# A change to a kernel

A Trainium2 kernel in raw Bass for eight cores. Each change is traced through the code before it is run; then its result is given, and at the end why.

## The inputs

From the reference program:

~~~python
kernel_name = 'mk_seq_preln_d1_jaxref_1024_e22fb6'
def setup_inputs(seed: int = 0):
    np.random.seed(seed)
    _w = jnp.asarray
    def _L0_attn_setup():
        import jax, jax.numpy as jnp
        import numpy as np
        import math
        D_MODEL, HEADS, KQ = (1024, 16, 64)
        B, S = (4, 2048)
        key = jax.random.key(seed)
        k0, k1, k2, k3, k4 = jax.random.split(key, 5)
        scale = D_MODEL ** (-0.5)
        return {'x_BSE': jax.random.normal(k0, (B, S, D_MODEL), dtype=jnp.float32), 'w_q': jax.random.normal(k1, (D_MODEL, HEADS, KQ), dtype=jnp.float32) * scale, 'w_k': jax.random.normal(k2, (D_MODEL, HEADS, KQ), dtype=jnp.float32) * scale, 'w_v': jax.random.normal(k3, (D_MODEL, HEADS, KQ), dtype=jnp.float32) * scale, 'w_o': jax.random.normal(k4, (D_MODEL, HEADS, KQ), dtype=jnp.float32) * scale}
    _L0_attn_in = _L0_attn_setup()
    def _L0_ffn_setup():
        import jax, jax.numpy as jnp
        import numpy as np
        N_HEADS = 4
        RAILS = 64
        RAIL_W = 16
        MULT = 4
        N_EMBD = RAILS * RAIL_W
        B, T = (4, 2048)
        key = jax.random.key(seed)
        k1, k2, k3, k4 = jax.random.split(key, 4)
        x = jax.random.normal(k1, (B, T, N_EMBD), dtype=jnp.float32)
        rail_maker = jax.random.normal(k2, (N_HEADS, RAILS, RAIL_W, RAIL_W), dtype=jnp.float32) * 0.02
        rail_up_proj = jax.random.normal(k3, (N_HEADS, RAILS, RAIL_W * MULT, RAIL_W), dtype=jnp.float32) * 0.02
        w_cproj = jax.random.normal(k4, (N_EMBD, N_EMBD * MULT * N_HEADS), dtype=jnp.float32) * 0.02
        return {'x': x, 'rail_maker': rail_maker, 'rail_up_proj': rail_up_proj, 'w_cproj': w_cproj}
    _L0_ffn_in = _L0_ffn_setup()
    _d = {
        "L0_attn_x_BSE": _L0_attn_in["x_BSE"],
        "L0_attn_w_q": _L0_attn_in["w_q"],
        "L0_attn_w_k": _L0_attn_in["w_k"],
        "L0_attn_w_v": _L0_attn_in["w_v"],
        "L0_attn_w_o": _L0_attn_in["w_o"],
        "L0_ffn_rail_maker": _L0_ffn_in["rail_maker"],
        "L0_ffn_rail_up_proj": _L0_ffn_in["rail_up_proj"],
        "L0_ffn_w_cproj": _L0_ffn_in["w_cproj"],
    }
    _x0 = _d["L0_attn_x_BSE"]
    _d["L0_attn_x_BSE"] = jax.random.normal(jax.random.fold_in(jax.random.key(seed), 1), (16, 2048, 1024), dtype=_x0.dtype)
    del _x0
    return _d
~~~

## The kernel

This version passes the check below. Parts that the changes do not touch are left out, as marked.

~~~python
import numpy as np
import ml_dtypes
import concourse.bass as bass
import concourse.mybir as mybir
from concourse.bass_utils import run_bass_kernel_spmd
F32 = mybir.dt.float32
BF16 = mybir.dt.bfloat16
AF = mybir.ActivationFunctionType
ALU = mybir.AluOpType
AX = mybir.AxisListType
S = 2048
E = 1024
NCH = 8
NPAIR = 8
MSHIFT = 60.0
STEPS = [(b, kt) for b in range(4) for kt in range(4 * b + 4)]
NST = len(STEPS)
NIT = NPAIR * NST
DIAG = [i for i, (b, kt) in enumerate(STEPS) if kt >= 4 * b]
BLOCK_END = {i: b for i, (b, kt) in enumerate(STEPS) if kt == 4 * b + 3}
NU = 64
UNITS = [(0, 0), (0, 1), (1, 0), (1, 1), (0, 2), (0, 3), (1, 2), (1, 3)]
UNITS += [(g, tt) for g in range(2, 16) for tt in range(4)]
FIRST = {g: UNITS.index((g, 0)) for g in range(16)}
LAST = {UNITS.index((g, 3)): g for g in range(16)}
SB = 16512
O_X = 0
O_R = (65536, 98304)
O_SL = (131072, 147456)
O_P = 163840
O_DN = 172032
O_W = 180224
O_STG = 188416
O_XC = 196608
O_MEAN = 204800
O_RS = 206848
O_CONST = 208896
UNIT_MM = {"K": 8, "Q": 8, "V": 32, "NK": 4, "NQ": 4, "NX": 1, "BC": 2, "RL": 16, "M": 8, "E": 8, "O": 8}
UNIT_COST = {"K": 4, "Q": 4, "V": 1.3, "NK": 2, "NQ": 2, "NX": 1, "BC": 1, "RL": 1, "M": 4, "E": 4, "O": 4}
def pair_units(s, p):
    names = ["K0", "Q0", "K1", "Q1", "K2", "Q2", "K3", "Q3", "V0", "NK0", "NQ0", "V1", "NX0", "V2", "V3", "BC0"]
    return [(nm[:-1], s, p, int(nm[-1])) for nm in names]
def plan(s):
    if s == 0:
        before = []
        names = ["K0", "Q0", "V0", "K1", "Q1", "K2", "Q2", "K3", "Q3", "NK0", "NQ0", "NX0"]
        for nm in names:
            before.append((nm[:-1], s, 0, int(nm[-1])))
        before.append(("BC", s, 0, 0))
    else:
        before = pair_units(s, 0)
    by_step = []
    for p in range(NPAIR - 1):
        us = pair_units(s, p + 1)
        if s == 0 and p == 0:
            us = [("V", 0, 0, i) for i in range(1, 4)] + us + [("RL", 0, 0, i) for i in range(8)]
        items = [(u, j) for u in us for j in range(UNIT_MM[u[0]])]
        total = sum(UNIT_COST[u[0]] for u, j in items)
        width = [512 - 128 * max(0, kt - 4 * b) for b, kt in STEPS]
        chunks = [[] for _ in STEPS]
        done, t, upto = 0.0, 0, width[0] / sum(width)
        for u, j in items:
            while done / total >= upto and t < NST - 1 and (j == 0 or u[0] not in ("NK", "NQ")):
                t += 1
                upto += width[t] / sum(width)
            chunks[t].append((u, j))
            done += UNIT_COST[u[0]]
        by_step += chunks
    own = [[] for _ in STEPS]
    for i in range(64):
        own[12 + i * 12 // 64].append((("O", s, 0, i // 8), i % 8))
        own[24 + i * 8 // 64].append((("O", s, 1, i // 8), i % 8))
    for i in range(32):
        own[32 + i * 8 // 32].append((("O", s, 2, i // 8), i % 8))
    own[35] += [(("M", s, 1, 0), j) for j in range(8)]
    own[38] += [(("E", s, 1, 0), j) for j in range(8)]
    by_step += own
    behind = [("O", s, 2, ec) for ec in range(4, 8)] + [("O", s, 3, ec) for ec in range(4)]
    behind += [("M", s, 1, 1)] + [("O", s, 3, ec) for ec in range(4, 8)] + [("E", s, 1, 1)]
    return before, by_step, behind
SUMS_BEFORE = {
    ("K", 0): [(k, sp, h) for sp in range(2) for h in range(2) for k in "ME"],
    ("Q", 0): [("M", 2, 0), ("E", 2, 0), ("M", 2, 1), ("E", 2, 1), ("M", 3, 0)],
    ("V", 0): [("E", 3, 0), ("M", 3, 1), ("E", 3, 1)],
}
PLAN = [plan(0), plan(1)]
UID = {}
for _s in range(2):
    _b, _st, _h = PLAN[_s]
    for _u in _b:
        UID[_u] = len(UID)
    for _c in _st:
        for _u, _j in _c:
            if _j == 0:
                UID[_u] = len(UID)
    for _u in _h:
        UID[_u] = len(UID)
NF = len(UID)
def ln_index(s, second, sp):
    return 4 * (2 * s + second) + sp - 4
FF_NORMS = [
    {0: (0, 1, 2), 2: (0, 1, 3), 8: (1, 0, 0), 14: (1, 0, 1), 20: (1, 0, 2), 26: (1, 0, 3)},
    {0: (1, 1, 2), 2: (1, 1, 3)},
]
LN_ORDER = [(s, second, sp) for s in range(2) for second in range(2) for sp in range(4)][4:]
LI = {}
for _s in range(2):
    for _k in sorted(FF_NORMS[_s]):
        LI[FF_NORMS[_s][_k]] = len(LI)
def build_program():
    nc = bass.Bass("TRN2", target_bir_lowering=False)
    xt = nc.dram_tensor("xt", [2, E, S], F32, kind="ExternalInput").ap()
    wqkv = nc.dram_tensor("wqkv", [NPAIR, 3, 128, 1024], F32, kind="ExternalInput").ap()
    wo = nc.dram_tensor("wo", [128, 8192], F32, kind="ExternalInput").ap()
    wcp = nc.dram_tensor("wcp", [16, 128, 8192], F32, kind="ExternalInput").ap()
    mkT = nc.dram_tensor("mkT", [128, 1024], F32, kind="ExternalInput").ap()
    upT = nc.dram_tensor("upT", [128, 4096], F32, kind="ExternalInput").ap()
    y = nc.dram_tensor("y", [2, E, S], F32, kind="ExternalOutput").ap()
    wcpb = nc.dram_tensor("wcpb", [16, 128, 8192], BF16, kind="Internal").ap()
    wob = nc.dram_tensor("wob", [128, 8192], BF16, kind="Internal").ap()
    railsd = nc.dram_tensor("railsd", [128, 4096], BF16, kind="Internal").ap()
# ... lines 122 to 141 left out
    def sb(name, shape, dt, off):
        return nc.alloc_sbuf_tensor_at(name, shape, dt, offset=SB + off)
    xbuf = sb("xbuf", [128, 16384], F32, O_X)
    lnt = [sb("ln1_0", [128, 16384], BF16, O_R[0]), sb("ln1_1", [128, 16384], BF16, O_R[1])]
# ... lines 146 to 155 left out
    ks = [sb("ks%d" % i, [128, 2048], BF16, O_SL[i] + 4096) for i in range(2)]
    vs = [sb("vs%d" % i, [128, 4096], BF16, O_SL[i] + 8192) for i in range(2)]
    wot = [sb("wot%d" % i, [128, 8192], BF16, O_SL[i]) for i in range(2)]
    wff = [sb("wff%d" % i, [128, 8192], BF16, O_SL[i]) for i in range(2)]
# ... lines 160 to 166 left out
    sq = {"K": sb("sqk", [128, 2048], BF16, O_XC), "Q": sb("sqq", [128, 2048], BF16, O_XC + 4096)}
# ... lines 168 to 186 left out
    psS = nc.alloc_psum_tensor("psS", [128, 2048], F32)
    psA = nc.alloc_psum_tensor("psA", [128, 1024], F32)
    psF = nc.alloc_psum_tensor("psF", [128, 1024], F32)
    def fbank(uid):
        return psF[:, 512 * (uid % 2):512 * (uid % 2) + 512]
    def cbank(n):
        b = n % 3
        return psF[:, 0:512] if b == 2 else psA[:, 512 * b:512 * b + 512]
    lbank = psF[:, 512:1024]
    from contextlib import ExitStack
    stack = ExitStack()
    def sem(name):
        return stack.enter_context(nc.semaphore(name))
# ... lines 200 to 204 left out
    rail_ld = sem("rail_ld")
# ... lines 206 to 208 left out
    w_in = {"K": sem("wk_in"), "Q": sem("wq_in"), "V": sem("wv_in")}
# ... lines 210 to 252 left out
    c_add = sem("c_add")
    def slot(s, p):
        return (s + p) % 2
    def wff_of(s, g):
        return wff[(slot(s, 7) + g) % 2]
    def ends(chunk):
        return [u for u, j in chunk if j == UNIT_MM[u[0]] - 1]
    def ln_src(key, c):
        s, second, sp = key
        if s == 1 and not second:
            return stg[c % 4][:]
        return xbuf[:, c * 2048 + sp * 512:c * 2048 + sp * 512 + 512]
    def ln_dst(key, c):
        s, second, sp = key
        t = ln2[s] if second else lnt[s]
        return t[:, c * 2048 + sp * 512:c * 2048 + sp * 512 + 512]
    def diag_index(T):
        return (T // NST) * len(DIAG) + DIAG.index(T % NST)
    def width(it):
        b, kt = STEPS[it % NST]
        return 512 - 128 * max(0, kt - 4 * b)
    def block_index(s, it):
        if 0 <= it < NIT and it % NST in BLOCK_END:
            return (s * NPAIR + it // NST) * 4 + BLOCK_END[it % NST]
        return None
    NV = 6
    def n_mean_bank(sp):
        return psS[:, 512 * sp:512 * sp + 512]
    def n_sqr_bank(sp):
        return psA[:, 512 * (sp % 2):512 * (sp % 2) + 512]
    def wait_unit_out(eng, u):
        eng.wait_ge(f_out[UID[u] % 2], UID[u] // 2 + 1)
    def wait_unit_mm(eng, u):
        eng.wait_ge(f_mm, UID[u] + 1)
    def wait_mean_mm(eng, key):
        if ("M",) + key in UID:
            wait_unit_mm(eng, ("M",) + key)
        else:
            eng.wait_ge(l_mm, 2 * LI[key] + 1)
    def wait_square_mm(eng, key):
        if ("E",) + key in UID:
            wait_unit_mm(eng, ("E",) + key)
        else:
            eng.wait_ge(l_mm, 2 * LI[key] + 2)
    def wait_var(eng, key):
        if ("E",) + key in UID:
            wait_unit_out(eng, ("E",) + key)
        else:
            eng.wait_ge(l_var, LI[key] + 1)
    def tensor(pe):
        def unit(u, j):
            kind, s, p, i = u
            uid = UID[u]
            ps = fbank(uid)
            n = s * NPAIR + p
            end = j == UNIT_MM[kind] - 1
            if j == 0:
# ... lines 310 to 319 left out
            if kind in ("K", "Q"):
                w = wk if kind == "K" else wq
                mm = pe.matmul(ps, w[:, 128 * j:128 * j + 128],
                               lnt[s][:, j * 2048 + i * 512:j * 2048 + i * 512 + 512],
                               start=(j == 0), stop=end)
            elif kind == "V":
                tt, c = divmod(j, 8)
                tok = c * 2048 + i * 512 + tt * 128
                mm = pe.matmul(ps[:, 128 * tt:128 * tt + 128], lnt[s][:, tok:tok + 128],
                               wv[:, 128 * c:128 * c + 128], start=(c == 0), stop=(c == 7))
            elif kind in ("NK", "NQ"):
                if j == 0:
                    pe.wait_ge(sq_ev, 8 * n + 7 + (kind == "NQ"))
                mm = pe.matmul(ps[32 * j:32 * j + 32, :], ind[:], sq[kind[1]][:, 512 * j:512 * j + 512],
                               start=True, stop=True, tile_position=(0, 32 * j))
            elif kind == "NX":
                pe.wait_ge(sp_ev, 2 * n + 2)
                mm = pe.matmul(ps[0:2, 0:8], grp[:, 4:6], spread[:], start=True, stop=True)
            elif kind == "BC":
                if j == 0:
                    pe.wait_ge(bd_ev, n + 1)
                mm = pe.matmul(ps[:, 4 * j:4 * j + 4], sel[:, 128 * j:128 * j + 128], bd[:, 0:4],
                               start=True, stop=True)
            elif kind == "RL":
# ... lines 344 to 346 left out
                G = 4 * i + g
                mm = pe.matmul(ps[32 * t:32 * t + 32, 128 * g:128 * g + 128],
                               mkb[32 * t:32 * t + 32, 32 * G:32 * G + 32],
                               upb[32 * t:32 * t + 32, 128 * G:128 * G + 128],
                               start=True, stop=True, tile_position=(32 * t, 32 * t))
            elif kind == "O":
                if i == 0 and j == 0:
                    pe.wait_ge(wo_in, 16 * (s + 1))
                    pe.wait_ge(avt_ev, (s * NPAIR + 7) * 4 + p + 1)
                mm = pe.matmul(ps, wot[1 - slot(s, 7)][:, 1024 * j + 128 * i:1024 * j + 128 * i + 128],
                               avt[s][:, j * 2048 + p * 512:j * 2048 + p * 512 + 512],
                               start=(j == 0), stop=end)
            else:
                k = ln_index(s, p, i)
                if kind == "M":
                    pe.wait_ge(ln_cast, 8 * k + j + 1)
                else:
                    pe.wait_ge(ln_sq, 8 * k + j + 1)
                mm = pe.matmul(ps, onesm[:], xc[:, 512 * j:512 * j + 512], start=(j == 0), stop=end)
            if end:
                mm.then_inc(f_mm, 1)
        def scores(s, it):
            p, t = divmod(it, NST)
            b, kt = STEPS[t]
            T = s * NIT + it
            w = width(it)
            sl = slot(s, p)
            if t == 0:
                wait_unit_out(pe, ("K", s, p, 3))
                wait_unit_out(pe, ("Q", s, p, 3))
            if it >= 2:
                pe.wait_ge(p_exp, T - 1)
            elif it == 0 and s == 1:
                pe.wait_ge(gelu, 2 * NU)
            for hh in range(2):
                mm = pe.matmul(
                    psS[:, (T % 2) * 1024 + 512 * hh + 512 - w:(T % 2) * 1024 + 512 * hh + 512],
                    ks[sl][64 * hh:64 * hh + 64, 128 * kt:128 * kt + 128],
                    qs[sl][64 * hh:64 * hh + 64, 512 * b + 512 - w:512 * b + 512],
                    start=True, stop=True)
            mm.then_inc(sc_mm, 1)
        def values(s, it):
            p, t = divmod(it, NST)
            b, kt = STEPS[t]
            T = s * NIT + it
            w = width(it)
            bi = (s * NPAIR + p) * 4 + b
            sl = slot(s, p)
            if s == 0 and p == 0:
                if kt == 4 * b:
                    wait_unit_out(pe, ("V", s, p, b))
            elif t == 0:
                wait_unit_out(pe, ("V", s, p, 3))
                wait_unit_out(pe, ("V", s, p, 2))
            if it == 0:
                pe.wait_ge(ones_set, 2 * (s + 1))
            if kt == 0 and bi > 0:
                pe.wait_ge(d_cp, bi)
                pe.wait_ge(n_cp, bi)
            if kt >= 4 * b:
                pe.wait_ge(p_mask, diag_index(T) + 1)
            elif it >= NIT - 2:
                pe.wait_ge(p_exp, T + 1)
            for hh in range(2):
                mm = pe.matmul(
                    psA[:, 512 * hh + 512 - w:512 * hh + 512],
                    vs[sl][:, 256 * kt + 128 * hh:256 * kt + 128 * hh + 128],
                    pt[T % 4][:, 512 * hh + 512 - w:512 * hh + 512],
                    start=(kt == 0), stop=(kt == 4 * b + 3))
            if kt == 4 * b + 3:
                mm.then_inc(av_blk, 1)
        def rail(s, u, h):
            g, tt = UNITS[u]
            G = 2 * g + h
            c = G % 8
            qn = (s * NU + u) * 2 + h
            if qn > s * 2 * NU:
                pe.wait_ge(gelu, qn)
            else:
                pe.wait_ge(p_exp, (s + 1) * NIT)
                pe.wait_ge(rail_ld, 16 * (s + 1))
# ... lines 428 to 435 left out
        def norm_sum(key, square):
            k = ln_index(*key)
            if square:
                pe.wait_ge(l_mean, LI[key] + 1)
            elif LI[key] > 0:
                pe.wait_ge(l_var, LI[key])
            for c in range(NCH):
                pe.wait_ge(ln_sq if square else ln_cast, 8 * k + c + 1)
                mm = pe.matmul(lbank, onesm[:], xc[:, 512 * c:512 * c + 512],
                               start=(c == 0), stop=(c == 7))
            mm.then_inc(l_mm, 1)
        def first_sums(kind, sp, h):
# ... lines 448 to 451 left out
            for c in range(4 * h, 4 * h + 4):
                if kind == "M":
                    mm = pe.matmul(n_mean_bank(sp), onesf[:],
                                   xbuf[:, c * 2048 + sp * 512:c * 2048 + sp * 512 + 512],
                                   start=(c == 0), stop=(c == 7))
                else:
                    if c % 2 == 0:
                        pe.wait_ge(n_sq, NCH * sp + c + 2)
                    mm = pe.matmul(n_sqr_bank(sp), onesm[:], nsq[sp % 2][:, 512 * c:512 * c + 512],
                                   start=(c == 0), stop=(c == 7))
            if h == 1:
                mm.then_inc(n_mean if kind == "M" else n_sqr, 1)
        pe.wait_ge(consts_in, 80)
        for s in range(2):
            before, by_step, behind = PLAN[s]
            if s == 1:
                pe.wait_ge(c_add, NU * NCH)
                pe.wait_ge(l_var, 6)
            else:
                pe.wait_ge(onesf_set, 1)
            for u in before:
# ... lines 473 to 477 left out
            for it in range(NIT + 2):
                if it < NIT:
                    scores(s, it)
                    for u, j in by_step[it]:
                        unit(u, j)
                if it >= 3 and STEPS[(it - 3) % NST][1] == 0:
                    values(s, it - 3)
                if it >= 2 and STEPS[(it - 2) % NST][1] != 0:
                    values(s, it - 2)
            for u in behind:
# ... lines 488 to 491 left out
                for j in range(UNIT_MM[u[0]]):
                    unit(u, j)
            pe.wait_ge(d_cp, (s + 1) * NPAIR * 4)
            pe.wait_ge(n_cp, (s + 1) * NPAIR * 4)
            for u in range(NU):
                g, tt = UNITS[u]
                if u == FIRST[g]:
                    pe.wait_ge(wff_in[(slot(s, 7) + g) % 2], 16 * (8 * s + g // 2 + 1))
                for ec in range(NCH):
                    if ec == 0 and u - 1 in FF_NORMS[s]:
# ... lines 502 to 522 left out
    def scalar(act):
        def cast(key, c):
            s, second, sp = key
            k = ln_index(*key)
            if c == 0:
                if k > 0:
                    wait_square_mm(act, LN_ORDER[k - 1])
                if second:
                    wait_unit_out(act, ("O", s, sp, 7))
                    wait_unit_out(act, ("O", s, sp, 6))
                elif s == 0:
                    act.wait_ge(x_in[sp], 32)
            act.copy(xc[:, 512 * c:512 * c + 512], ln_src(key, c)).then_inc(ln_cast, 1)
        def mean_out(key, ps, out):
            k = ln_index(*key)
            wait_mean_mm(act, key)
            if k > 0:
                act.wait_ge(ln_done, 8 * k)
            act.copy(mean[:], ps)
            act.activation(rs[:], ps, AF.Square).then_inc(out, 1)
        def rstd(key):
            k = ln_index(*key)
            wait_var(act, key)
            act.activation(rs[:], rs[:], AF.Ln, bias=crow[:, 0:1]).then_inc(ln_log, 1)
            act.wait_ge(ln_log, k + 1)
            act.activation(rs[:], rs[:], AF.Exp, scale=-0.5).then_inc(ln_rs, 1)
        def unit(u):
            kind, s, p, i = u
            uid = UID[u]
            if kind == "K":
                wait_unit_mm(act, u)
                act.copy(ks[slot(s, p)][:, 512 * i:512 * i + 512], fbank(uid)).then_inc(f_out[uid % 2], 1)
            elif kind == "M":
                mean_out((s, p, i), fbank(uid), f_out[uid % 2])
        def bound(s, p):
            n = s * NPAIR + p
            act.wait_ge(pr_ev, n + 1)
            act.activation(lpr[:], pr[:], AF.Ln).then_inc(lpr_ev, 1)
            act.wait_ge(lpr_ev, n + 1)
            act.activation(bd[:], lpr[:], AF.Exp, scale=0.5).then_inc(bd_ev, 1)
        def exps(s, it):
            p, t = divmod(it, NST)
            b, kt = STEPS[t]
            T = s * NIT + it
            w = width(it)
            n = s * NPAIR + p
            if t == 0:
                wait_unit_out(act, ("BC", s, p, 0))
            act.wait_ge(sc_mm, T + 1)
            for hh in range(2):
# ... lines 573 to 577 left out
        def den_out(bi):
            act.wait_ge(av_blk, bi + 1)
            if bi >= 2:
                act.wait_ge(avt_ev, bi - 1)
            act.copy(dt_[bi % 2][0:64, :], psA[64:128, 0:512])
            act.copy(dt_[bi % 2][64:128, :], psA[0:64, 512:1024]).then_inc(d_cp, 1)
        def gelus(s, u, h):
            qn = (s * NU + u) * 2 + h
            act.wait_ge(r_mm, qn + 1)
            if u == 1 and h == 0:
                act.wait_ge(avt_ev, (s + 1) * NPAIR * 4)
            act.activation(hT[u % 2][:, 2048 * h:2048 * h + 2048], psS[:], AF.Gelu).then_inc(gelu, 1)
        def first_squares(sp, h):
            act.wait_ge(x_in[2 * sp + h], 16)
            if sp >= 2 and h == 0:
                act.wait_ge(n_sqr, sp - 1)
            for c in range(4 * h, 4 * h + 4):
                xs = xbuf[:, c * 2048 + sp * 512:c * 2048 + sp * 512 + 512]
                act.activation(nsq[sp % 2][:, 512 * c:512 * c + 512], xs, AF.Square).then_inc(n_sq, 1)
        def first_mean(sp):
            act.wait_ge(n_mean, sp + 1)
            if sp >= 2:
                act.wait_ge(n_mul, NV * (sp - 1))
                act.wait_ge(n_mulg, (NCH - NV) * (sp - 1))
            act.activation(nrs[sp % 2][:], n_mean_bank(sp), AF.Square).then_inc(n_msq, 1)
        def first_rstd(sp):
            act.wait_ge(n_var, sp + 1)
            act.activation(nrs[sp % 2][:], nrs[sp % 2][:], AF.Ln, bias=crow[:, 0:1]).then_inc(n_log, 1)
            act.wait_ge(n_log, sp + 1)
            act.activation(nrs[sp % 2][:], nrs[sp % 2][:], AF.Exp, scale=-0.5).then_inc(n_rs, 1)
        def first_q_out(i):
            u = ("Q", 0, 0, i)
            wait_unit_mm(act, u)
            act.copy(qs[slot(0, 0)][:, 512 * i:512 * i + 512], fbank(UID[u])).then_inc(f_out[UID[u] % 2], 1)
        def first_v_out():
            u = ("V", 0, 0, 0)
            wait_unit_mm(act, u)
            vv = vs[slot(0, 0)][:, 0:1024].rearrange("p (t c) -> p t c", c=256)
            pv = fbank(UID[u]).rearrange("p (t c) -> p t c", c=128)
            act.copy(vv[:, :, 0:64], pv[:, :, 0:64])
            act.copy(vv[:, :, 192:256], pv[:, :, 64:128]).then_inc(f_out[UID[u] % 2], 1)
        act.wait_ge(crow_set, 1)
        act.copy(crow[:, 1:2], crow[:, 0:1])
# ... lines 621 to 633 left out
        first_mean(3)
        first_rstd(3)
        first_v_out()
        for i in range(1, 4):
            unit(("K", 0, 0, i))
            first_q_out(i)
        for s in range(2):
            before, by_step, behind = PLAN[s]
            for u in before:
                if u[0] == "BC":
                    bound(s, 0)
                if s == 1:
                    unit(u)
            for it in range(NIT + 2):
                p, t = divmod(it, NST)
                if it < NIT:
                    exps(s, it)
                    if p == 7 and 26 <= t < 34:
                        cast((s, 1, 0), t - 26)
                    for u in ends(by_step[it]):
                        unit(u)
                    if p < 7 and (("V", s, p + 1, 3), 0) in by_step[it]:
                        bound(s, p + 1)
                    if p == 7 and t == 39:
                        rstd((s, 1, 0))
                bi = block_index(s, it - 2)
                if bi is not None:
                    den_out(bi)
            for c in range(NCH):
                cast((s, 1, 1), c)
            for u in behind:
                unit(u)
            gelus(s, 0, 0)
            gelus(s, 0, 1)
            rstd((s, 1, 1))
            for u in range(NU):
                if u - 1 in FF_NORMS[s]:
                    mean_out(FF_NORMS[s][u - 1], lbank, l_mean)
                if u in FF_NORMS[s] and FF_NORMS[s][u][1] == 1:
                    for c in range(NCH):
                        cast(FF_NORMS[s][u], c)
                if u + 1 < NU:
                    gelus(s, u + 1, 0)
# ... lines 677 to 679 left out
    def vector(dve):
        def squares(key):
            k = ln_index(*key)
            wait_mean_mm(dve, key)
            for c in range(NCH):
                dve.tensor_mul(xc[:, 512 * c:512 * c + 512], xc[:, 512 * c:512 * c + 512],
                               xc[:, 512 * c:512 * c + 512]).then_inc(ln_sq, 1)
        def variance(key, ps, out):
            wait_square_mm(dve, key)
            if ("M",) + key in UID:
                wait_unit_out(dve, ("M",) + key)
            else:
                dve.wait_ge(l_mean, LI[key] + 1)
            dve.tensor_tensor(rs[:], ps, rs[:], ALU.subtract).then_inc(out, 1)
        def normed(key, c0, n):
            s, second, sp = key
# ... lines 696 to 699 left out
            for i in range(n + lag):
                c = c0 + i
                if i < n:
                    if s == 1 and not second:
                        m = 16 * sp + 8 + c
                        dve.wait_ge(st_in[m % 4], 16 * (m // 4 + 1))
                    if 8 * k + c >= 4:
                        dve.wait_ge(ln_done, 8 * k + c - 3)
                    dve.tensor_tensor(stg[c % 4][:], ln_src(key, c), mean[:], ALU.subtract).then_inc(ln_sub, 1)
                c -= lag
                if c >= c0:
                    dve.wait_ge(ln_sub, 8 * k + c + 1)
                    dve.tensor_tensor(ln_dst(key, c), stg[c % 4][:], rs[:], ALU.mult).then_inc(ln_done, 1)
        def unit(u):
            kind, s, p, i = u
            uid = UID[u]
            ps = fbank(uid)
            out = f_out[uid % 2]
            n = s * NPAIR + p
            if kind == "Q":
                wait_unit_mm(dve, u)
                dve.tensor_copy(qs[slot(s, p)][:, 512 * i:512 * i + 512], ps).then_inc(out, 1)
            elif kind == "V":
                wait_unit_mm(dve, u)
                vv = vs[slot(s, p)][:, 1024 * i:1024 * i + 1024].rearrange("p (t c) -> p t c", c=256)
                pv = ps.rearrange("p (t c) -> p t c", c=128)
                dve.tensor_copy(vv[:, :, 0:64], pv[:, :, 0:64])
                dve.tensor_copy(vv[:, :, 192:256], pv[:, :, 64:128]).then_inc(out, 1)
            elif kind in ("NK", "NQ"):
                q = kind == "NQ"
                wait_unit_mm(dve, u)
                dve.reduce_max(gmx[:, q:q + 1], ps, axis=AX.X).then_inc(out, 1)
                if n > 0:
                    wait_unit_mm(dve, ("NX", (n - 1) // NPAIR, (n - 1) % NPAIR, 0))
                wait_unit_out(dve, u)
                dve.tensor_scalar(spread[:, 4 * q:4 * q + 4], grp[:, 0:4], gmx[:, q:q + 1], None,
                                  ALU.mult).then_inc(sp_ev, 1)
            elif kind == "NX":
                wait_unit_mm(dve, u)
                dve.tensor_copy(nmx[:], ps[0:2, 0:8]).then_inc(out, 1)
                wait_unit_out(dve, u)
                dve.reduce_max(kmx[:], nmx[:, 0:4], axis=AX.X).then_inc(km_ev, 1)
                dve.wait_ge(km_ev, n + 1)
                dve.tensor_scalar(pr[:], nmx[:, 4:8], kmx[:, 0:1], 1e-18,
                                  ALU.mult, ALU.max).then_inc(pr_ev, 1)
            elif kind == "BC":
                wait_unit_mm(dve, u)
                dve.tensor_scalar(bias[n % 2][:], ps[:, 0:8], -0.125, MSHIFT,
                                  ALU.mult, ALU.add).then_inc(out, 1)
            elif kind == "RL":
                wait_unit_mm(dve, u)
                dve.tensor_copy(railt[:, 512 * i:512 * i + 512], ps).then_inc(out, 1)
            elif kind == "O":
                wait_unit_mm(dve, u)
                if i == 0:
                    dve.wait_ge(x_in[2 * p], 16 * (s + 1))
                    dve.wait_ge(x_in[2 * p + 1], 16 * (s + 1))
                xx = xbuf[:, i * 2048 + p * 512:i * 2048 + p * 512 + 512]
                dve.tensor_add(xx, xx, ps).then_inc(out, 1)
            elif kind == "M":
                squares((s, p, i))
            elif kind == "E":
                variance((s, p, i), ps, out)
        def mask(s, it):
            T = s * NIT + it
            w = width(it)
            dve.wait_ge(p_exp, T + 1)
            pv = pt[T % 4].ap().rearrange("p (h q) -> p h q", h=2)[:, :, 512 - w:640 - w]
            dve.tensor_tensor(pv, pv, mask2.ap().rearrange("p (h q) -> p h q", h=2),
                              ALU.mult).then_inc(p_mask, 1)
        def num_out(bi):
            dve.wait_ge(av_blk, bi + 1)
            if bi >= 2:
                dve.wait_ge(avt_ev, bi - 1)
            dve.tensor_copy(nt[bi % 2][0:64, :], psA[0:64, 0:512])
            dve.tensor_copy(nt[bi % 2][64:128, :], psA[64:128, 512:1024]).then_inc(n_cp, 1)
        def den_reciprocal(bi, r):
            if r == 0:
                dve.wait_ge(d_cp, bi + 1)
            dve.reciprocal(dt_[bi % 2][:, 128 * r:128 * r + 128],
                           dt_[bi % 2][:, 128 * r:128 * r + 128]).then_inc(d_rc, 1)
# ... lines 781 to 797 left out
                dve.tensor_tensor(lnt[0][:, c * 2048 + sp * 512:c * 2048 + sp * 512 + 512], nst[c][:],
                                  nrs[sp % 2][:], ALU.mult).then_inc(n_mul, 1)
        dve.memset(crow[:, 0:1], 1e-5).then_inc(crow_set, 1)
        dve.memset(onesf[:], 1.0 / 1024.0).then_inc(onesf_set, 1)
        dve.wait_ge(consts_in, 80)
        for sp in range(4):
            first_norm(sp)
        for s in range(2):
            before, by_step, behind = PLAN[s]
            for u in before:
                if s == 1 or u[0] not in ("Q", "V"):
                    unit(u)
            for it in range(NIT + 2):
                if it >= 1 and (it - 1) % NST in DIAG and it - 1 < NIT:
                    mask(s, it - 1)
                if it < NIT:
                    for u in ends(by_step[it]):
                        unit(u)
                bi = block_index(s, it - 2)
                if bi is not None:
                    num_out(bi)
                for r in range(4):
                    bi = block_index(s, it - 3 - r)
                    if bi is not None:
                        den_reciprocal(bi, r)
            for j, u in enumerate(behind):
                if j < 4:
                    den_reciprocal((s + 1) * NPAIR * 4 - 1, j)
                unit(u)
                if 4 <= j < 8:
                    normed((s, 1, 0), 2 * j - 8, 2)
            for u in range(NU):
                for ec in range(NCH):
                    n = (s * NU + u) * NCH + ec
                    g, tt = UNITS[u]
                    xx = xbuf[:, ec * 2048 + tt * 512:ec * 2048 + tt * 512 + 512]
                    dve.wait_ge(c_mm, n + 1)
                    dve.tensor_add(xx, xx, cbank(u * NCH + ec)).then_inc(c_add, 1)
                    if u == 0:
                        normed((s, 1, 1), ec, 1)
                    if ec == 0 and u - 1 in FF_NORMS[s]:
                        squares(FF_NORMS[s][u - 1])
                    if ec == 5 and u - 1 in FF_NORMS[s]:
                        variance(FF_NORMS[s][u - 1], lbank, l_var)
                    if u - 2 in FF_NORMS[s]:
                        normed(FF_NORMS[s][u - 2], ec, 1)
    def gpsimd(gp):
        def w_load(kind, n):
            i = ("K", "Q", "V").index(kind)
            gp.dma_start((wk, wq, wv)[i][:], wqkv[n % NPAIR, i]).then_inc(w_in[kind], 16)
        def square(u):
            kind, s, p, i = u
            n = s * NPAIR + p
            wait_unit_out(gp, u)
            if i == 0 and n > 0:
                wait_unit_mm(gp, ("N" + kind, (n - 1) // NPAIR, (n - 1) % NPAIR, 0))
            src = (ks if kind == "K" else qs)[slot(s, p)][:, 512 * i:512 * i + 512]
            gp.tensor_tensor(sq[kind][:, 512 * i:512 * i + 512], src, src, ALU.mult).then_inc(sq_ev, 1)
        def unit(u):
            kind, s, p, i = u
            if kind in ("K", "Q"):
                square(u)
            if kind in ("K", "Q", "V") and i == 3 and p < 7:
                wait_unit_mm(gp, u)
                w_load(kind, s * NPAIR + p + 1)
        def product(s, bi):
            gp.wait_ge(d_rc, 4 * bi + 4)
            gp.wait_ge(n_cp, bi + 1)
            p, b = divmod(bi - s * NPAIR * 4, 4)
            if s == 0 and p == 3 and b == 0:
                gp.wait_ge(rail_st, 16)
            gp.tensor_tensor(avt[s][:, p * 2048 + b * 512:p * 2048 + b * 512 + 512],
                             nt[bi % 2][:], dt_[bi % 2][:], ALU.mult).then_inc(avt_ev, 1)
        def staged_casts(key):
            k = ln_index(*key)
            wait_square_mm(gp, LN_ORDER[k - 1])
            for c in range(NCH):
                m = 16 * key[2] + c
                gp.wait_ge(st_in[m % 4], 16 * (m // 4 + 1))
                gp.tensor_copy(xc[:, 512 * c:512 * c + 512], stg[c % 4][:]).then_inc(ln_cast, 1)
        def first_products(sp):
            gp.wait_ge(n_rs, sp + 1)
            gp.wait_ge(n_sub, NCH * sp + NCH - NV)
            for c in range(NV, NCH):
                gp.tensor_tensor(lnt[0][:, c * 2048 + sp * 512:c * 2048 + sp * 512 + 512], nst[c][:],
                                 nrs[sp % 2][:], ALU.mult).then_inc(n_mulg, 1)
# ... lines 884 to 886 left out
        for s in range(2):
            before, by_step, behind = PLAN[s]
            for i in range(2):
                vv = vs[i].ap().rearrange("p (t c) -> p t c", c=256)
                gp.memset(vv[:, :, 64:192], 1.0).then_inc(ones_set, 1)
            if s == 0:
                first_products(0)
                first_products(1)
            for u in before:
                if s == 0 and (u[0], u[3]) == ("Q", 0):
                    first_products(2)
                if s == 0 and (u[0], u[3]) == ("K", 1):
                    first_products(3)
                unit(u)
            if s == 0:
                gp.dma_start(mkb[:], mkT).then_inc(mkup_in, 16)
                gp.dma_start(upb[:], upT).then_inc(mkup_in, 16)
            for it in range(NIT):
                p, t = divmod(it, NST)
                for u in ends(by_step[it]):
                    unit(u)
                if s == 0 and t in (6, 26):
                    i = 2 * p + (t == 26)
                    if i >= 4:
                        gp.wait_ge(wcp_st[i % 4], 16 * (i // 4))
                    gp.dma_start(wcpb[i], wcp[i]).then_inc(wcp_st[i % 4], 16)
                if s == 0 and p == 0 and t == 16:
                    gp.dma_start(wob, wo).then_inc(wob_st, 16)
                bi = block_index(s, it - 6)
                if bi is not None:
                    product(s, bi)
            product(s, (s + 1) * NPAIR * 4 - 1)
            if s == 0:
                for u in range(NU):
                    if u in FF_NORMS[s] and FF_NORMS[s][u][1] == 0:
                        staged_casts(FF_NORMS[s][u])
                gp.wait_ge(r_mm, 2 * NU)
                for kind in ("K", "Q", "V"):
                    w_load(kind, NPAIR)
                gp.wait_ge(c_mm, NU * NCH)
    def sync(sy):
        for dst, src in [(onesm, h_onesm), (mask2, h_mask), (ind, h_ind), (sel, h_sel), (grp, h_grp)]:
            sy.dma_start(dst[:], src.ap()).then_inc(consts_in, 16)
        def x_load(s, sp):
            xv = xbuf.ap().rearrange("p (c t) -> p c t", t=2048)
            xr = xt[s].rearrange("(c p) t -> p c t", p=128)
            for h in range(2):
                sy.dma_start(xv[:, 4 * h:4 * h + 4, 512 * sp:512 * sp + 512],
                             xr[:, 4 * h:4 * h + 4, 512 * sp:512 * sp + 512]).then_inc(x_in[2 * sp + h], 16)
        def stage(key, second_time, c):
            sp = key[2]
            k = ln_index(*key)
            m = 16 * sp + 8 * second_time + c
            if second_time:
                if c < 4:
                    sy.wait_ge(ln_cast, 8 * k + c + 5)
                else:
                    sy.wait_ge(ln_done, 8 * k + c - 3)
            elif c < 4:
                sy.wait_ge(ln_done, 8 * (k - 1) + c + 5)
            else:
                sy.wait_ge(ln_cast, 8 * k + c - 3)
            sy.dma_start(stg[m % 4][:], xt[1, 128 * c:128 * c + 128, 512 * sp:512 * sp + 512]
                         ).then_inc(st_in[m % 4], 16)
        def wff_load(s, g):
            sy.wait_ge(wcp_st[g % 4], 16 * (g // 4 + 1))
            sy.dma_start(wff_of(s, g)[:], wcpb[g]).then_inc(wff_in[(slot(s, 7) + g) % 2], 16)
        for sp in range(4):
            x_load(0, sp)
        for s in range(2):
            before, by_step, behind = PLAN[s]
            if s == 0:
                wait_unit_out(sy, ("RL", 0, 0, 6))
                wait_unit_out(sy, ("RL", 0, 0, 7))
                sy.dma_start(railsd, railt[:]).then_inc(rail_st, 16)
                sy.wait_ge(rail_st, 16)
            wait_unit_mm(sy, ("BC", s, 7, 0))
            sy.dma_start(rails[:], railsd).then_inc(rail_ld, 16)
            sy.wait_ge(av_blk, (s * NPAIR + 7) * 4)
            sy.wait_ge(wob_st, 16)
            sy.dma_start(wot[1 - slot(s, 7)][:], wob).then_inc(wo_in, 16)
            sy.wait_ge(av_blk, (s + 1) * NPAIR * 4)
            wff_load(s, 0)
            wait_unit_mm(sy, ("O", s, 3, 7))
            wff_load(s, 1)
            for u in range(NU):
                g, tt = UNITS[u]
                if u - 1 in LAST and LAST[u - 1] < 14:
                    sy.wait_ge(c_mm, (s * NU + u) * NCH)
                    wff_load(s, LAST[u - 1] + 2)
                if u in FF_NORMS[s] and FF_NORMS[s][u][1] == 0:
                    for c in range(8):
                        stage(FF_NORMS[s][u], 0, c)
                if u - 1 in FF_NORMS[s] and FF_NORMS[s][u - 1][1] == 0:
                    for c in range(8):
                        stage(FF_NORMS[s][u - 1], 1, c)
                if g == 15:
                    for ec in range(NCH):
                        sy.wait_ge(c_add, (s * NU + u) * NCH + ec + 1)
                        sy.dma_start(y[s, 128 * ec:128 * ec + 128, 512 * tt:512 * tt + 512],
                                     xbuf[:, ec * 2048 + tt * 512:ec * 2048 + tt * 512 + 512]
                                     ).then_inc(y_out[tt], 16)
                    if s == 0 and tt > 0:
                        sy.wait_ge(y_out[tt - 1], 128)
                        x_load(1, tt - 1)
            if s == 0:
                sy.wait_ge(y_out[3], 128)
                x_load(1, 3)
        for tt in range(4):
            sy.wait_ge(y_out[tt], 256)
    block = stack.enter_context(nc.Block())
    block.tensor(tensor)
# ... lines 999 to 1002 left out
    stack.close()
    return nc
_NC_CACHE = {}
def _get_nc():
    if "nc" not in _NC_CACHE:
        _NC_CACHE["nc"] = build_program()
    return _NC_CACHE["nc"]
def _host_layouts(w_q, w_k, w_v, w_o, rail_maker, rail_up_proj, w_cproj):
    def by_pair(w):
        w = np.asarray(w, dtype=np.float32).reshape(8, 128, 8, 128)
        return w.transpose(2, 1, 0, 3).reshape(NPAIR, 128, 1024)
    wqkv_h = np.ascontiguousarray(np.stack([by_pair(w_k), by_pair(w_q), by_pair(w_v)], axis=1))
    woT = np.asarray(w_o, dtype=np.float32).reshape(E, E).T
# ... lines 1016 to 1023 left out
    for G in range(32):
        h4, g8 = divmod(G, 8)
        for t in range(4):
# ... lines 1027 to 1031 left out
            upT_h[32 * t + 16:32 * t + 32, 128 * G + 64:128 * G + 128] = up[h4, r1].T
    return wqkv_h, wo_h, wcp_h, mkT_h, upT_h
def kernel(L0_attn_x_BSE, L0_attn_w_q, L0_attn_w_k, L0_attn_w_v, L0_attn_w_o,
           L0_ffn_rail_maker, L0_ffn_rail_up_proj, L0_ffn_w_cproj):
# ... lines 1036 to 1042 left out
    for c in range(8):
        in_maps.append({
            "xt": np.ascontiguousarray(xt_full[2 * c:2 * c + 2]),
            "wqkv": wqkv_h, "wo": wo_h, "wcp": wcp_h, "mkT": mkT_h, "upT": upT_h,
# ... lines 1047 to 1049 left out
    out = np.concatenate(shards, axis=0)
    return np.ascontiguousarray(out.transpose(0, 2, 1)).astype(np.float32)
~~~

## The check

Each version is built for the chip and then run in the instruction-level simulator with its race detector on. The run must end, and the outputs must be finite and agree with the reference within bounds. A version can fail by a data race, a semaphore race, a deadlock, NaN or inf, wrong values, a read of memory that it has not written, or a refusal by the build. The simulator fills memory that was never written with NaN and refuses most reads of bytes that still belong to an earlier tile. The race detector takes semaphore waits and drains, with what follows from them, as order. Queue order serves between TensorE's matmuls and transposes, except in the row-tile case below; on another engine it does not order a compute instruction's write after an earlier compute instruction's read, whatever the distance. It also counts as data races, when nothing orders them, two engines on one PSUM bank and 32-partition quadrant, reads included; two matmuls from different row tiles of one tiling mode into one bank and quadrant; and two Pool instructions in which different Q7 cores both read or both write the same 16 partitions, the cores being counted from each operand's start partition. A wait on an engine's compute instruction covers its earlier compute instructions. Most reads of SBUF or PSUM bytes last written under another tensor's name are refused, padding included.

## Change 1, to the kernel above

~~~diff
--- before.py
+++ after.py
@@ -36,9 +36,11 @@
 O_RS = 206848
 O_CONST = 208896
 UNIT_MM = {"K": 8, "Q": 8, "V": 32, "NK": 4, "NQ": 4, "NX": 1, "BC": 2, "RL": 16, "M": 8, "E": 8, "O": 8}
-UNIT_COST = {"K": 4, "Q": 4, "V": 1.3, "NK": 2, "NQ": 2, "NX": 1, "BC": 1, "RL": 1, "M": 4, "E": 4, "O": 4}
+UNIT_COST = {"K": 4, "Q": 4, "V": 1.3, "NK": 3, "NQ": 3, "NX": 8, "BC": 4, "RL": 1, "M": 4, "E": 4, "O": 4}
 def pair_units(s, p):
-    names = ["K0", "Q0", "K1", "Q1", "K2", "Q2", "K3", "Q3", "V0", "NK0", "NQ0", "V1", "NX0", "V2", "V3", "BC0"]
+    names = ["K0", "Q0", "K1", "Q1", "K2", "Q2", "K3", "Q3", "NK0", "V0", "NQ0", "V1", "NX0", "V2", "V3", "BC0"]
+    if p == NPAIR - 1:
+        names = ["K0", "Q0", "K1", "Q1", "K2", "Q2", "K3", "Q3", "NK0", "NQ0", "NX0", "V0", "BC0"]
     return [(nm[:-1], s, p, int(nm[-1])) for nm in names]
 def plan(s):
     if s == 0:
@@ -53,20 +55,22 @@
     for p in range(NPAIR - 1):
         us = pair_units(s, p + 1)
         if s == 0 and p == 0:
-            us = [("V", 0, 0, i) for i in range(1, 4)] + us + [("RL", 0, 0, i) for i in range(8)]
+            us = [("V", 0, 0, i) for i in range(1, 4)] + [("RL", 0, 0, i) for i in range(8)] + us
         items = [(u, j) for u in us for j in range(UNIT_MM[u[0]])]
         total = sum(UNIT_COST[u[0]] for u, j in items)
         width = [512 - 128 * max(0, kt - 4 * b) for b, kt in STEPS]
         chunks = [[] for _ in STEPS]
         done, t, upto = 0.0, 0, width[0] / sum(width)
         for u, j in items:
-            while done / total >= upto and t < NST - 1 and (j == 0 or u[0] not in ("NK", "NQ")):
+            while (done / total >= upto or u[0] == "BC") and t < NST - 1 and (j == 0 or u[0] not in ("NK", "NQ")):
                 t += 1
                 upto += width[t] / sum(width)
             chunks[t].append((u, j))
             done += UNIT_COST[u[0]]
         by_step += chunks
     own = [[] for _ in STEPS]
+    for i in range(96):
+        own[i // 8].append((("V", s, 7, 1 + i // 32), i % 32))
     for i in range(64):
         own[12 + i * 12 // 64].append((("O", s, 0, i // 8), i % 8))
         own[24 + i * 8 // 64].append((("O", s, 1, i // 8), i % 8))
@@ -84,6 +88,18 @@
     ("V", 0): [("E", 3, 0), ("M", 3, 1), ("E", 3, 1)],
 }
 PLAN = [plan(0), plan(1)]
+def after_block(p, b):
+    if p == NPAIR - 1 or (p == NPAIR - 2 and b == 3):
+        return 3
+    return (10, 6, 3, 6)[b]
+RECIPS = {}
+PRODUCTS = {}
+for _p in range(NPAIR):
+    for _b in range(4):
+        _end = _p * NST + max(i for i, (b, kt) in enumerate(STEPS) if b == _b)
+        for _r in range(4):
+            RECIPS.setdefault(_end + after_block(_p, _b) + _r, []).append((_p, _b, _r))
+        PRODUCTS.setdefault(_end + after_block(_p, _b) + 3, []).append((_p, _b))
 UID = {}
 for _s in range(2):
     _b, _st, _h = PLAN[_s]
@@ -392,7 +408,7 @@
             w = width(it)
             bi = (s * NPAIR + p) * 4 + b
             sl = slot(s, p)
-            if s == 0 and p == 0:
+            if p == 7 or (s == 0 and p == 0):
                 if kt == 4 * b:
                     wait_unit_out(pe, ("V", s, p, b))
             elif t == 0:
@@ -652,7 +668,7 @@
                         cast((s, 1, 0), t - 26)
                     for u in ends(by_step[it]):
                         unit(u)
-                    if p < 7 and (("V", s, p + 1, 3), 0) in by_step[it]:
+                    if p < 7 and t == NST - 3:
                         bound(s, p + 1)
                     if p == 7 and t == 39:
                         rstd((s, 1, 0))
@@ -721,10 +737,9 @@
                 dve.tensor_copy(qs[slot(s, p)][:, 512 * i:512 * i + 512], ps).then_inc(out, 1)
             elif kind == "V":
                 wait_unit_mm(dve, u)
-                vv = vs[slot(s, p)][:, 1024 * i:1024 * i + 1024].rearrange("p (t c) -> p t c", c=256)
-                pv = ps.rearrange("p (t c) -> p t c", c=128)
-                dve.tensor_copy(vv[:, :, 0:64], pv[:, :, 0:64])
-                dve.tensor_copy(vv[:, :, 192:256], pv[:, :, 64:128]).then_inc(out, 1)
+                vv = vs[slot(s, p)][:, 1024 * i:1024 * i + 1024].rearrange("p (t x c) -> p t x c", x=4, c=64)
+                pv = ps.rearrange("p (t x c) -> p t x c", x=2, c=64)
+                dve.tensor_copy(vv[:, :, 0:4:3, :], pv).then_inc(out, 1)
             elif kind in ("NK", "NQ"):
                 q = kind == "NQ"
                 wait_unit_mm(dve, u)
@@ -816,10 +831,9 @@
                 bi = block_index(s, it - 2)
                 if bi is not None:
                     num_out(bi)
-                for r in range(4):
-                    bi = block_index(s, it - 3 - r)
-                    if bi is not None:
-                        den_reciprocal(bi, r)
+                for p, b, r in RECIPS.get(it, []):
+                    if (p, b) != (7, 3):
+                        den_reciprocal((s * NPAIR + p) * 4 + b, r)
             for j, u in enumerate(behind):
                 if j < 4:
                     den_reciprocal((s + 1) * NPAIR * 4 - 1, j)
@@ -912,9 +926,9 @@
                     gp.dma_start(wcpb[i], wcp[i]).then_inc(wcp_st[i % 4], 16)
                 if s == 0 and p == 0 and t == 16:
                     gp.dma_start(wob, wo).then_inc(wob_st, 16)
-                bi = block_index(s, it - 6)
-                if bi is not None:
-                    product(s, bi)
+                for p2, b2 in PRODUCTS.get(it, []):
+                    if (p2, b2) != (7, 3):
+                        product(s, (s * NPAIR + p2) * 4 + b2)
             product(s, (s + 1) * NPAIR * 4 - 1)
             if s == 0:
                 for u in range(NU):
@@ -960,7 +974,7 @@
                 wait_unit_out(sy, ("RL", 0, 0, 7))
                 sy.dma_start(railsd, railt[:]).then_inc(rail_st, 16)
                 sy.wait_ge(rail_st, 16)
-            wait_unit_mm(sy, ("BC", s, 7, 0))
+            wait_unit_mm(sy, ("V", s, 7, 3))
             sy.dma_start(rails[:], railsd).then_inc(rail_ld, 16)
             sy.wait_ge(av_blk, (s * NPAIR + 7) * 4)
             sy.wait_ge(wob_st, 16)
~~~

### Trace

1. Hunks in order.
   - `UNIT_COST`, `pair_units`: new costs. NK0 goes ahead of V0. Pair 7 keeps only V0, with order NK0, NQ0, NX0, V0, BC0.
   - `plan`: for s=0, p=0 the RL units (fbank, `railt`) move ahead of pair 1. BC is forced to the last step. V(s,7,1..3) go to `own[0..11]`.
   - `after_block`, `RECIPS`, `PRODUCTS`: new steps for `den_reciprocal` and `product` (`dt_`, `nt`, `avt`, `d_rc`, `avt_ev`).
   - `values`: for p=7 the wait on V is per block.
   - scalar: `bound` runs at t=37 (`pr_ev`, `lpr`, `bd`, `bd_ev`).
   - vector: the V copy becomes one 4-D copy; reciprocals come from `RECIPS`.
   - gpsimd: products come from `PRODUCTS`.
   - sync: `rails` loads after V(s,7,3) instead of BC(s,7,0).

2. Unit numbers. STEPS has 4, 8, 12 and 16 steps per block, so NST=40 and NIT=320. Pair 7 loses three V units from pair 6's steps and `own` gives three back before O(s,0,0), so O, M, E and `behind` keep their numbers and their `fbank` parity. UID is assigned where `_j == 0`, in the order PE issues the units, and the chunks of the units that the change moves remain sequential. `wait_unit_mm` stays a correct count on `f_mm` for the units that the change moves. The start waits of `unit` (lines 310 to 319) are left out.

3. Does a V unit of pair 7 reach `values` in time? 96 matmuls at 8 per step put V1 in steps 0 to 3, V2 in 4 to 7, V3 in 8 to 11. Block 1's kt=4 is step 8, issued at trip 10; block 2's kt=8 is step 20; block 3's kt=12 is step 36. Each executes `wait_unit_out(pe, ("V", s, p, b))` after the unit was issued. Tiles kt<4b belong to units waited for in earlier blocks, and block 0 waits for V0. Complete.

4. Bytes under the late V units. DVE writes `vs[slot(s,7)]`, last read by pair 5; the wait on `f_mm` follows those matmuls on PE. `wot[1 - slot(s, 7)]` is the other slot. `wff_load(s, 0)` into this slot waits for `av_blk` of all pair 7. `wv` for pair 7 was loaded after V(s,6,3), and the p<7 condition prevents a later reload; the s=1 reload waits `r_mm` 2*NU. If `rails` lies over the weights, `wait_unit_mm(sy, ("V", s, 7, 3))` now follows the last `wv` read, and V3's number is above BC's, so the old wait is implied. Then `wot` is loaded after step 11, while O at step 12 waits on `wo_in`; sync needs nothing from PE beyond step 11, so there is only a stall.

5. The new copy. `vv` is [128,4,4,64], sliced `0:4:3` gives x=0 and 3: columns 0-63 and 192-255 of each 256. `pv` is [128,4,2,64]. Shapes agree, destination steps are 256, 192, 1 within the partition, and the columns match those of the two removed copies. The memset of 64:192 is untouched. Source fp32 PSUM to bf16 SBUF is permitted on VectorE; partition plus three dimensions fits the 4-D tensor layout that the Trainium skill's SBUF page describes. Its one increment covers both halves.

6. Can `bound` at t=37 hang? ACT has finished exps(37) and waits `pr_ev`, which NX's DVE unit gives. Widths sum to 17408. For ordinary pairs the total cost is 462.4 and NX starts at 363.2, which is 13674 of 17408; block 3 starts at 9984, so step 31. For pair 7: 280/337.6 gives 14438, step 32. For s=0, p=0: 616/715.2 gives 14994, step 33. DVE before that needs masks only through step 32, none on diagonal steps 36 to 39. PE reaches NX with `p_exp` from steps before 37. `bound` therefore completes.

7. BC at step 39: the while loop raises t to 39 at j=0 and stops. PE's `bd_ev` wait comes after scores(39), which need exps(37), already done before `bound`. DVE does mask(38) first, needing exps(38), which ACT issues after `bound`. exps(40) then waits for BC's output. No cycle. `bd` and `lpr` reuse is ordered through BC output back to ACT at t=0 of the next pair.

8. NK ahead of V0: NK waits `sq_ev` 8n+7, the seventh square, K3; NQ waits 8n+8. Both squares are issued at trips no later than the units' chunk, as K3 and Q3 come before them. NX still waits 2n+2 on `sp_ev`, fed by DVE. `spread` is rewritten after the previous NX via `wait_unit_mm`. These close.

9. Reciprocal order, in steps of a pair: block 0 ends at 3, recips 13 to 16; block 1 ends at 11, 17 to 20; block 2 ends at 23, 26 to 29; block 3 ends at 39, 45 to 48, that is 5 to 8 of the next pair. Pair 6 block 3: 282 to 285; pair 7: 286-289, 294-297, 306-309; (7,3) is excluded and done in `behind`. Counts `4 * bi + 4` therefore keep ascending order, and products follow at 16, 20, 29, 48, then 285, 289, 297, 309.

10. Are two slots of `dt_`/`nt` enough with the later recips? `den_out` for block 0 runs at step 5 and needs the previous pair's block 2 product (29). Block 1 at 13 needs the previous block 3 product, at step 8. Block 2 at 25 needs product 16. Block 3 at 41 needs product 20. In pair 7: 285 needs 269, 293 needs 285, 305 needs 289, 321 needs 297. Every producer trip precedes the waiting one. `avt_ev` at `bi - 1` protects both buffers, and DVE's `d_cp` wait at r=0 covers r=1 to 3.

11. O waits: O(s,0) at step 12 needs the product at step 9, O(s,1) at 24 the one at 17, O(s,2) at 32 the one at 29. GpSimd's earlier waits are all for earlier trips. No cycle.

12. RL earlier, for s=0: V1 to V3 end at 1012, 2025 and 3038 of 17408, steps 2, 5 and 7, before their use. RL then follows. `mkb` and `upb` are issued by GpSimd before its step loop; RL's own wait lies in left-out lines. The `rail_st` gate at p=3, b=0 holds later than RL's end in pair 0. Any old contents under `railt` from the first norm are behind V3 and K3, which read `lnt[0]` of the last span.

13. Nothing found fails. The riskiest access is the `rails` load while V units still read `wv`, closed by the wait on V(s,7,3); next is the later reuse of `dt_`, closed by `act.wait_ge(avt_ev, bi - 1)`. The forecast is a pass, with residual doubt in the hidden waits of `unit`.

Verdict before the run: it passes the check (chance of passing: 86 in 100).

### Result

The version passed the check. It also gave the right result on a Trainium2 chip.

## Why change 1 passed

A near version failed with a data race:

~~~text
RaceCondition: Single-core race (core 0)
READ(wv_88) without proper synchronization with prior op WRITE(rails_91) that updates rail_ld to 16, but this READ only waited on rail_ld >= 0. The prior op is SDMA packets on HWDGE queue of SP (qSPDynamicHW) engines 0,1,2,3,4,5,6,7,8,9,10,11,12,13,14,15 (#14 on engine 0).
Prior Instruction I-27848 :  SP DMACopy out=[dt.bfloat16@rails_91_set:[[4096, 128], [1, 4096]]] in=[dt.bfloat16@railsd_set:[[4096, 128], [1, 4096]]] queue=qSPDynamicHW mode=Copy oob_is_err=True cce_op=AluOpType.bypass single_packet=False ant_dge_precooked=True  update:S[rail_ld]+=16
[cut]
~~~

From that version to this one:

~~~diff
--- before.py
+++ after.py
@@ -41,5 +41,5 @@
     names = ["K0", "Q0", "K1", "Q1", "K2", "Q2", "K3", "Q3", "NK0", "V0", "NQ0", "V1", "NX0", "V2", "V3", "BC0"]
     if p == NPAIR - 1:
-        names = ["K0", "Q0", "K1", "Q1", "K2", "Q2", "K3", "Q3", "NK0", "V0", "NQ0", "NX0", "BC0"]
+        names = ["K0", "Q0", "K1", "Q1", "K2", "Q2", "K3", "Q3", "NK0", "NQ0", "NX0", "V0", "BC0"]
     return [(nm[:-1], s, p, int(nm[-1])) for nm in names]
 def plan(s):
@@ -56,5 +56,5 @@
         us = pair_units(s, p + 1)
         if s == 0 and p == 0:
-            us = [("V", 0, 0, i) for i in range(1, 4)] + us + [("RL", 0, 0, i) for i in range(8)]
+            us = [("V", 0, 0, i) for i in range(1, 4)] + [("RL", 0, 0, i) for i in range(8)] + us
         items = [(u, j) for u in us for j in range(UNIT_MM[u[0]])]
         total = sum(UNIT_COST[u[0]] for u, j in items)
@@ -63,6 +63,5 @@
         done, t, upto = 0.0, 0, width[0] / sum(width)
         for u, j in items:
-            last = NST - 1 if u[0] == "BC" else NST - 4
-            while (done / total >= upto or u[0] == "BC") and t < last and (j == 0 or u[0] not in ("NK", "NQ")):
+            while (done / total >= upto or u[0] == "BC") and t < NST - 1 and (j == 0 or u[0] not in ("NK", "NQ")):
                 t += 1
                 upto += width[t] / sum(width)
@@ -91,5 +90,5 @@
 PLAN = [plan(0), plan(1)]
 def after_block(p, b):
-    if p == NPAIR - 1:
+    if p == NPAIR - 1 or (p == NPAIR - 2 and b == 3):
         return 3
     return (10, 6, 3, 6)[b]
@@ -976,5 +975,5 @@
                 sy.dma_start(railsd, railt[:]).then_inc(rail_st, 16)
                 sy.wait_ge(rail_st, 16)
-            wait_unit_mm(sy, ("BC", s, 7, 0))
+            wait_unit_mm(sy, ("V", s, 7, 3))
             sy.dma_start(rails[:], railsd).then_inc(rail_ld, 16)
             sy.wait_ge(av_blk, (s * NPAIR + 7) * 4)
~~~

The place most easily broken is the weight area in pair 7. The change moves V(s,7,1..3) out of the pair-6 steps into `own[i // 8]`, steps 0 to 11 of pair 7, so 96 matmuls read `wv` after BC, which sits in the last step of pair 6. Sync then writes `rails`. The message shows that this write conflicts with `wv`: READ(wv_88) against WRITE(rails_91).

The line that keeps it right is `wait_unit_mm(sy, ("V", s, 7, 3))`. `f_mm` reaches that unit's number only when its last matmul has completed, and V3 is the last reader of `wv` for that s.

The near version kept `wait_unit_mm(sy, ("BC", s, 7, 0))`. That count can be met before V1 to V3 have read `wv`, so the DMA into `rails` could land before or during their reads. The printed part of the message does not name the reader, but the code leaves only these. `rail_ld` going to 16 marks the load of s=0, only V matmuls read `wv`, and those issued after BC(0,7,0) and before PE's first wait on `rail_ld` are V(0,7,1..3).

In the kernel before the change, BC was a sound wait because `pair_units` put V0 to V3 ahead of BC0. The deciding rule is the check's: the detector takes semaphore waits, with what follows from them, as order between the two accesses. The message names the DMA write as the prior op and the `wv` read as the later one; the wait on V3 puts the write after that read. The other differences between the two versions are order and timing; none of them alters what sync waits for.

The trace in hindsight. The forecast was right. Step 4 decided it: the `rails` load follows the last `wv` read, and V3's number lies above BC's, so the old wait is implied. Recounted: widths 17408, costs 462.4, 337.6 and 715.2, NX at steps 31, 32 and 33, reciprocal and product trips, and two-slot reuse. 

Step 4's "If `rails` lies over the weights" rested on left-out allocations; the near run's message settles that the two overlap. Step 2 left PE's start waits of `unit` open, and step 12 left RL's own wait open while its remark on what lies under `railt` assumed a placement not printed. The pass settles these for the check, and the correct chip result agrees.

To carry over. When units that read a buffer are moved later than the unit whose completion licensed its overwrite, check that the overwriting DMA's wait names the new last reader.
